# A change to a kernel

A Trainium2 kernel in Tile. Each change is traced through the code before it is run; then its result is given, and at the end why.

## The inputs

From the reference program:

~~~python
kernel_name = 'mk_conv_attn_hybrid_d2_conv_nchw128_c3f0bf'
~~~

The reference program's inputs, by name, type and shape:

~~~text
x: float32 [4, 128, 64, 64]
L0_conv_Wq: float32 [2, 4, 32, 128]
L0_conv_Wk: float32 [2, 4, 32, 128]
L0_conv_Wv: float32 [2, 4, 32, 128]
L0_conv_Wo: float32 [2, 4, 128, 32]
L0_conv_cpe_w: float32 [128, 1, 3, 3]
L0_conv_cpe_b: float32 [128]
L0_conv_ln_g: float32 [1, 128, 1, 1]
L0_conv_ln_b: float32 [1, 128, 1, 1]
L1_attn_W: float32 [384, 128]
L1_attn_b: float32 [384]
L1_ffn_W: float32 [128, 128]
L1_ffn_V: float32 [128, 128]
L1_ffn_gamma: float32 [128]
L1_ffn_beta: float32 [128]
~~~

## The kernel

This version passes the check below. Parts that the changes do not touch are left out, as marked.

~~~python
import math
from contextlib import ExitStack
import concourse.bass as bass
import concourse.tile as tile
from concourse import mybir
from concourse.masks import make_identity
from concourse._compat import with_exitstack
F32 = mybir.dt.float32
BF16 = mybir.dt.bfloat16
AF = mybir.ActivationFunctionType
ALU = mybir.AluOpType
AX = mybir.AxisListType
PSUM = bass.MemoryType.PSUM
ENGINES = [getattr(mybir.EngineType, e) for e in ("PE", "DVE", "Activation", "Pool", "SP")]
P = 128
B, H, W = 4, 64, 64
T = H * W
WS = 16
NB = H // WS
WT = WS * WS
BR, HEADS, HD = 2, 4, 32
KR = 2
BLOCKS = ((0, 6, 0), (6, 10, 4), (10, 16, 8))
BAND = WS * W
NCH = BAND // P
BIG = 1.0e30
LAM = 0.5
SEGS = 128
SEG = T // SEGS
NH = 2 * NB
HSEGS = SEGS // NH
WARM = 11
TOL = 5e-7
TINY, HUGE = 1e-30, 1e30
QROWS = 4
NQT = WS // QROWS
QT = QROWS * WS
QKEY0 = (0, 2, 6, 8)
@with_exitstack
def conv_attn_hybrid(ctx: ExitStack, tc: tile.TileContext, ins: dict, out: bass.AP):
    nc = tc.nc
    fast = ExitStack()
    const = fast.enter_context(tc.tile_pool(name="const", bufs=1))
    dram = fast.enter_context(tc.tile_pool(name="dram", bufs=1, space=bass.MemoryType.DRAM))
    dram4 = fast.enter_context(tc.tile_pool(name="dram4", bufs=4, space=bass.MemoryType.DRAM))
    resd = [dram.tile([P, 2 * NB, BAND // 2], F32, name=f"resd{b}") for b in range(B)]
    def loaded(name, shape, dt=F32, src=None, eng=None):
        t = const.tile(shape, dt, name=name)
        (eng or nc.sync).dma_start(t, ins[name] if src is None else src)
        return t
    ident = const.tile([P, P], F32, name="ident")
    make_identity(nc, ident)
    ones = const.tile([P, P], F32, name="ones")
    nc.vector.memset(ones, 1.0)
    zeros = const.tile([P, P], BF16, name="zeros")
    nc.vector.memset(zeros, 0.0)
    causal = const.tile([P, P], F32, name="causal")
    nc.vector.memset(causal, 1.0)
    nc.gpsimd.affine_select(
        out=causal,
        in_=causal,
        compare_op=ALU.is_ge,
        fill=0.0,
        base=0,
        pattern=[[1, P]],
        channel_multiplier=-1,
    )
    mhalf = const.tile([P, NCH], F32, name="mhalf")
    nc.vector.memset(mhalf, -0.5)
    main, layer0 = ExitStack(), ExitStack()
    p1, p2, p3, px, p6 = (
        main.enter_context(tc.tile_pool(name=name, bufs=bufs, side="right"))
        for name, bufs in (("p1", 1), ("p2", 2), ("p3", 3), ("px", 3), ("p6", 6))
    )
    a1 = layer0.enter_context(tc.tile_pool(name="a1", bufs=1))
    a2 = layer0.enter_context(tc.tile_pool(name="a2", bufs=2))
    ps = main.enter_context(tc.tile_pool(name="ps", bufs=8, space=PSUM))
# ... lines 78 to 80 left out
    def load_head(n):
        b, wi = bands[n]
        heads[n] = a1.tile([P, P], F32, tag="head", name="head")
        nc.sync.dma_start(heads[n], ins["xt"][b, wi, :, 0, :])
    def load(n, pieces=1):
        b, wi = bands[n]
        xin[n] = p3.tile([P, NCH, P], F32, tag="xin", name="xin")
        for k in range(pieces):
            js = slice(k * NCH // pieces, (k + 1) * NCH // pieces)
            nc.sync.dma_start(xin[n][:, js, :], ins["xt"][b, wi, :, js, :])
    load(0, 2)
    load_head(1)
# ... lines 93 to 105 left out
    ab = loaded("ab", [P, 3])
    abv = loaded("abv", [P, P], src=ins["abv"].partition_broadcast(P))
    fwT = loaded("fwT", [P, P])
    fvT = loaded("fvT", [P, P])
    gamma = loaded("gamma", [P, 1])
    beta = loaded("beta", [P, 1])
    ab1 = const.tile([P, 2], F32, name="ab1")
    def prepare():
        rect = math.sqrt(1.0 + LAM * LAM * (BR - 1))
        nc.vector.tensor_scalar(woT[:, 0], woT[:, 0], 1.0 / rect, None, ALU.mult)
        nc.vector.tensor_scalar(woT[:, 1], woT[:, 1], LAM / rect, None, ALU.mult)
        nc.vector.tensor_scalar(ab1, ab[:, :2], 1.0, None, ALU.add)
    dmax = const.tile([P, 16], F32, name="dmax")
    nc.vector.memset(dmax, 1.0)
    dmin = const.tile([P, 16], F32, name="dmin")
    nc.vector.memset(dmin, 1.0)
    v1s = []
    for i in range(2):
        t = const.tile([P, 4, P + 1], F32, name=f"v1_{i}")
        nc.vector.memset(t, 1.0)
        v1s.append(t)
    stats = const.tile([P, B * T // 512, 6], F32, name="stats")
    wx = const.tile([P, B, NH, SEG, HSEGS], F32, name="wx")
    def here():
        return len(nc.cur_bb.bb.instructions)
    first = here()
    def in_order(first):
        before = {}
        for ins in nc.cur_bb.bb.instructions[first:]:
            if ins.engine in ENGINES:
                if ins.engine in before:
                    tc.add_manual_dep(
# ... lines 138 to 145 left out
    def bank():
        return ps.tile([P, 512], F32, tag="bank", name="bank")
    def run(g):
        for _ in g:
            pass
    scale = HD ** -0.5
    def measured(pieces, eps, factors=False):
        n = len(pieces)
        st = p6.tile([P, 4, 6], F32, tag="st", name="st")
        mv = p6.tile([P, 4, 2], F32, tag="mv", name="mv")
        for j, piece in enumerate(pieces):
            nc.vector.bn_stats(st[:, j, :], piece)
        for j in range(n):
            nc.vector.bn_aggr(mv[:, j, :], st[:, j, :])
        if factors:
            both = p6.tile([P, 2, 4], F32, tag="both", name="both")
            rs = both[:, 0, :]
        else:
            rs = p6.tile([P, 4], F32, tag="rs", name="rs")
        nc.gpsimd.tensor_scalar(rs[:, :n], mv[:, :n, 1], eps, 1.0, ALU.add, ALU.mult)
        nc.gpsimd.tensor_tensor(rs[:, :n], rs[:, :n], mhalf[:, :n], ALU.pow)
        if factors:
            nc.gpsimd.tensor_tensor(both[:, 1, :n], mv[:, :n, 0], rs[:, :n], ALU.mult)
            return both
        return pieces, mv, rs
    def normed(found, tiles, tag):
        pieces, mv, rs = found
        xn = tiles.tile([P, 4, P], F32, tag=tag, name=tag)
        for j, piece in enumerate(pieces):
            nc.vector.tensor_scalar(
                xn[:, j, :], piece, mv[:, j, 0:1], rs[:, j : j + 1], ALU.subtract, ALU.mult
            )
        return xn
    def turned(xn, j0, n):
        tps = bank()
        for j in range(n):
            nc.tensor.transpose(tps[:, j * P : (j + 1) * P], xn[:, j0 + j, :], ident)
        return tps
    ypads = {}
    y2s = {}
    def padded(n):
        if n not in ypads:
            ypads[n] = a2.tile([P, WS + 2, W + 2], F32, tag="ypad", name="ypad")
        return ypads[n]
    def edges(n):
        y, wi = ypads[n], bands[n][1]
        below = wi < NB - 1
        ks = slice(1, WS + 1 + below)
        nc.gpsimd.tensor_copy(y[:, ks, 0:1], y[:, ks, 1:2])
        nc.gpsimd.tensor_copy(y[:, ks, W + 1 :], y[:, ks, W : W + 1])
        if wi == 0:
            nc.gpsimd.tensor_copy(y[:, 0, :], y[:, 1, :])
        if below:
            nc.gpsimd.tensor_copy(padded(n + 1)[:, 0, :], y[:, WS, :])
        else:
            nc.gpsimd.tensor_copy(y[:, WS + 1, :], y[:, WS, :])
    class Group:
        def __init__(self, n, j0, j1):
            self.n, self.j0, self.j1, self.k = n, j0, j1, j1 - j0
        def measure(self):
            b, wi = bands[self.n]
            pieces = [
                xin[self.n][:, j, :] if j < NCH else heads.pop(self.n + 1)
                for j in range(self.j0, self.j1)
            ]
            self.both = measured(pieces, 1e-6, True)
            self.small = self.k == 1
            if self.small:
                self.x = a1.tile([P, P], F32, tag="xfs", name="xfs")
            else:
                self.x = a2.tile([P, 4, P], F32, tag="xf", name="xf").rearrange("p j t -> p (j t)")
            nc.sync.dma_start(
                self.x[:, : self.k * P], ins["xc"][b, wi, :, self.j0 * P : self.j1 * P]
            )
        def send(self):
            self.there = dram4.tile([2, P, self.k], F32, tag=f"both_d{self.k}", name="both_d")
            nc.sync.dma_start(self.there.rearrange("f p j -> p f j"), self.both[:, :, : self.k])
        def spread(self):
            self.all = (a1 if self.small else a2).tile(
                [P, 2, P if self.small else 4 * P], F32, tag=f"all{self.small}", name="all"
            )
            nc.sync.dma_start(
                self.all[:, :, : self.k * P],
                self.there.rearrange("f p j -> f (p j)").partition_broadcast(P),
            )
        def scale(self):
            x = self.x[:, : self.k * P]
            nc.gpsimd.tensor_tensor(x, x, self.all[:, 0, : self.k * P], ALU.mult)
            nc.gpsimd.tensor_tensor(x, x, self.all[:, 1, : self.k * P], ALU.subtract)
        def evict(self):
            x = self.x[:, : self.k * P].rearrange("c (r w j) -> c j r w", r=2, w=W)
            def rows(dst, src):
                nc.scalar.activation(
                    dst[:, :, 1 : W + 1].rearrange("c (j r) w -> c j r w", r=src.shape[2]),
                    src,
                    AF.Identity,
                    bias=ln_b,
                    scale=ln_g,
                )
            y, k = padded(self.n), min(self.j1, NCH) - self.j0
            if k:
                rows(y[:, 2 * self.j0 + 1 : 2 * (self.j0 + k) + 1, :], x[:, :k])
# ... lines 248 to 250 left out
    def norm_rows(n):
        b, wi = bands[n]
        y = padded(n)
        below = wi < NB - 1
        first, end = (0 if wi == 0 else 1), NCH + below
        def evict(dst, src):
            nc.scalar.activation(dst, src, AF.Identity, bias=ln_b, scale=ln_g)
        groups = [(0, 4), (4, 8), (8, 9)] if wi == 0 else [(1, 5), (5, end)]
        found, xn = {}, {}
        def measure(g):
            if g < len(groups):
                pieces = [
                    xin[n][:, j, :] if j < NCH else heads.pop(n + 1) for j in range(*groups[g])
                ]
                found[g] = measured(pieces, 1e-6)
        def scale(g):
            if g < len(groups):
                xn[g] = normed(found.pop(g), a2, "xf")
        def turn(g):
            j0, j1 = groups[g]
            rows = turned(xn.pop(g), 0, j1 - j0)[:, : (j1 - j0) * P]
            rows = rows.rearrange("p (r w) -> p r w", w=W)
            k1 = min(2 * j1 + 1, WS + 2)
            evict(y[:, 2 * j0 + 1 : k1, 1 : W + 1], rows[:, : k1 - 2 * j0 - 1, :])
            if j1 > NCH:
                evict(padded(n + 1)[:, 1:3, 1 : W + 1], rows[:, 2 * (NCH - j0) :, :])
        measure(0)
        yield
        measure(1)
        yield
        scale(0)
        yield
        for g in range(len(groups)):
            turn(g)
            scale(g + 1)
            measure(g + 2)
            yield
        edges(n)
    def taps(y2, y, c0, width, each):
        for tap in range(9):
            dy, dx = divmod(tap, 3)
            src = y[:, dy : dy + WS, c0 + dx : c0 + dx + width]
            if tap == 0:
                nc.scalar.activation(y2, src, AF.Identity, bias=cpe_b, scale=cpe_w[:, 0:1])
            else:
                nc.vector.scalar_tensor_tensor(y2, src, cpe_w[:, tap : tap + 1], y2, ALU.mult, ALU.add)
            if tap % each == 0:
                yield
    diag = wx[:, B - 1].rearrange("p n s k -> p (n s k)")[:, : 9 * P]
    diag = diag.rearrange("p (t c) -> p t c", c=P)
    def multiply_first(wj):
        half, k = divmod(wj, 2)
        if k == 0:
            y2s[0, half] = a2.tile([P, 2, WT], F32, tag="y2w", name="y2w")
        y = ypads.pop(0) if wj == NB - 1 else ypads[0]
        cps = bank()[:, :WT]
        for tap in range(9):
            dy, dx = divmod(tap, 3)
            src = y[:, dy : dy + WS, wj * WS + dx : wj * WS + dx + WS]
            nc.tensor.matmul(cps, diag[:, tap, :], src, start=tap == 0, stop=tap == 8)
            if tap == 3:
                yield
        nc.scalar.activation(y2s[0, half][:, k, :], cps, AF.Identity, bias=cpe_b)
    def convolve_first(wj):
        half, k = divmod(wj, 2)
        if k == 0:
            y2s[0, half] = a2.tile([P, 2, WT], F32, tag="y2w", name="y2w")
        y2 = y2s[0, half][:, k, :].rearrange("p (r c) -> p r c", c=WS)
        run(taps(y2, ypads[0], wj * WS, WS, 8))
    def convolve(n, half):
        y = ypads[n] if half == 0 else ypads.pop(n)
        y2 = a1.tile([P, WS, 2 * WS], F32, tag="y2", name="y2")
        yield from taps(y2, y, half * 2 * WS, 2 * WS, 1)
        y2w = a2.tile([P, 2, WT], F32, tag="y2w", name="y2w")
        nc.scalar.copy(
            y2w.rearrange("p n (r c) -> p n r c", c=WS),
            y2.rearrange("p r (n c) -> p n r c", c=WS),
        )
        y2s[n, half] = y2w
    def window_inputs(w, n, wj):
        y2 = y2s[n, wj // 2][:, wj % 2, :]
        for name, wT in (("q", wqT), ("k", wkT)):
# ... lines 333 to 341 left out
            w[name] = a1.tile([P, BR * WT], F32, tag=name, name=name)
            nc.scalar.copy(w[name], pps)
            yield
        vps = bank()
        v_sb = a2.tile([P, 3, BR * P], F32, tag="v_sb", name="v_sb")
        for e in range(2):
# ... lines 348 to 353 left out
            )
        nc.scalar.copy(v_sb[:, 0::2, :], vps.rearrange("p (e t) -> p e t", e=2))
        nc.sync.dma_start(v_sb[:64, 1, :], v_sb[64:, 0, :])
        nc.sync.dma_start(v_sb[64:, 1, :], v_sb[:64, 2, :])
        w["v"] = v_sb
        yield
    pieces = [(br, n) for br in range(BR) for n in range(len(BLOCKS))]
    def spans(br, n):
        r0, r1, key0 = BLOCKS[n]
        return slice(br * WT + r0 * WS, br * WT + r1 * WS), br * WT + key0 * WS
    def logits(w):
# ... lines 365 to 368 left out
        for br, n in pieces:
            cols, k0 = spans(br, n)
            for h in range(HEADS):
                rows = slice(h * HD, (h + 1) * HD)
                nc.tensor.matmul(
                    sps[h][:, cols],
                    w["k"][rows, k0 : k0 + P],
                    w["q"][rows, cols],
                    start=False,
                    stop=(br, n) == pieces[-1],
                )
        for h in range(HEADS):
            es = a2.tile([P, BR * WT], F32, tag=f"es{h}", name=f"es{h}")
            nc.scalar.activation(es, sps[h], AF.Exp, scale=scale)
            w["es", h] = es
    def sums(w):
        dps = bank()
        for h in range(HEADS):
            rows = slice(h * HD, (h + 1) * HD)
            nc.tensor.matmul(dps[rows], ones[:, :HD], w["es", h], start=True, stop=True)
        den = a1.tile([P, BR * WT], F32, tag="den", name="den")
        nc.scalar.copy(den, dps)
        w["dc"] = a2.tile([P, 16], F32, tag="dc", name="dc")
        nc.sync.dma_start(w["dc"], den[::HD, :])
    def inverses(w):
        dc = w["dc"]
        nc.vector.tensor_tensor(dc, dc, pad_c, ALU.add)
        rc = a2.tile([P, 16], F32, tag="rc", name="rc")
        nc.vector.reciprocal(rc, dc)
        nc.vector.tensor_tensor(dmax, dmax, dc, ALU.max)
        nc.vector.tensor_tensor(dmin, dmin, dc, ALU.min)
        rd = dram4.tile([HEADS, BR * WT], F32, tag="rd", name="rd")
        nc.sync.dma_start(rd.rearrange("h (a e) -> (h a) e", e=16), rc)
        w["rd"] = rd
    def to_rows(w):
        w["rden"] = a1.tile([P, BR * WT], F32, tag="rden", name="rden")
        nc.sync.dma_start(w["rden"], w["rd"].unsqueeze(1).to_broadcast([HEADS, HD, BR * WT]))
    def weighted(w):
        ops = bank()
# ... lines 408 to 419 left out
        w["o"] = a1.tile([P, BR * WT], F32, tag="o_sb", name="o_sb")
        nc.scalar.copy(w["o"], ops)
    oTs = {}
    def scaled(n, wj, w):
        if wj == 0:
            oTs[n] = p1.tile([P, BR, WS, W], F32, tag="oT", name="oT")
        nc.gpsimd.tensor_tensor(
            oTs[n][:, :, :, wj * WS : (wj + 1) * WS],
            w["o"].rearrange("p (a r c) -> p a r c", a=BR, c=WS),
            w["rden"].rearrange("p (a r c) -> p a r c", a=BR, c=WS),
            ALU.mult,
        )
    states = {}
    class Half:
        def __init__(self, n, s):
            self.n, self.s = n, s
            self.b, self.hb = bands[n][0], 2 * bands[n][1] + s
    def output0(h):
        oT = oTs[h.n].rearrange("p a r c -> p a (r c)")
        h.x = px.tile([P, 4, P], F32, tag="x1", name="x1")
# ... lines 440 to 452 left out
            yps.rearrange("p (j c) -> p j c", c=P),
            xin[h.n][:, 4 * h.s : 4 * h.s + 4, :],
            ALU.add,
        )
        if h.s == 1:
            del oTs[h.n], xin[h.n]
    def measure(h):
        h.found = measured([h.x[:, j, :] for j in range(4)], 1e-5)
    def norm(h):
        h.xn = normed(h.found, p3, "xn")
    def turn(h):
        h.xl = p2.tile([P, 512], F32, tag="xl", name="xl")
        nc.scalar.copy(h.xl, turned(h.xn, 0, 4))
    def feature(h, m):
        zps = bank()
        nc.tensor.matmul(zps, awT[:, m * P : (m + 1) * P], h.xl, start=True, stop=True)
        low = p2.tile([P, 512], F32, tag="low", name="low")
        nc.scalar.activation(low, zps, AF.Exp, bias=ab[:, m : m + 1])
        f = p2.tile([P, 512], F32, tag=f"f{m}", name=f"f{m}")
        nc.vector.tensor_scalar(low, low, 1.0, None, ALU.min)
        nc.vector.scalar_tensor_tensor(f, zps, ab1[:, m : m + 1], low, ALU.add, ALU.max)
        return f
    def queries(h):
        h.qT = feature(h, 0)
    def keys(h):
        h.kT = feature(h, 1)
    def values(h):
        vvps = bank()
        for j in range(4):
            nc.tensor.matmul(
                vvps[:, j * P : (j + 1) * P],
                h.xl[:, j * P : (j + 1) * P],
                awT[:, 2 * P :],
                start=True,
# ... lines 487 to 495 left out
    def turn_keys(h):
        tps = bank()
        for j in range(4):
            nc.tensor.transpose(tps[:, j * P : (j + 1) * P], h.kT[:, j * P : (j + 1) * P], ident)
        h.k1 = p2.tile([P, 512], F32, tag="k1", name="k1")
        nc.scalar.copy(h.k1, tps)
    def scores(h):
        aps = bank()
        for j in range(4):
            c = slice(j * P, (j + 1) * P)
            nc.tensor.matmul(aps[:, c], h.kT[:, c], h.qT[:, c], start=True, stop=True)
        h.aT = p2.tile([P, 4, P], F32, tag="aT", name="aT")
        nc.vector.tensor_tensor(
            h.aT,
            aps.rearrange("p (j d) -> p j d", d=P),
            causal.unsqueeze(1).to_broadcast([P, 4, P]),
            ALU.mult,
        )
    def accumulate(h):
        h.states = [states.get(h.b)]
        count = 4 - (h.hb == NH - 1)
        for e in range(2):
            dps = bank()
            ds = [dps[:, i * (P + 1) : (i + 1) * (P + 1)] for i in range(min(2, count - 2 * e))]
            for i, d in enumerate(ds):
                j = 2 * e + i
                nc.tensor.matmul(
                    d, h.k1[:, j * P : (j + 1) * P], h.v1[:, j, :], start=True, stop=True
                )
            for d in ds:
                new = p6.tile([P, P + 1], F32, tag="state", name="state")
                if h.states[-1] is None:
                    nc.vector.tensor_copy(new, d)
                else:
                    nc.vector.tensor_tensor(new, h.states[-1], d, ALU.add)
                h.states.append(new)
        states[h.b] = h.states[-1]
    def attend(h, e):
# ... lines 534 to 544 left out
                    start=False,
                    stop=True,
                )
        rd = p3.tile([P, 2, 1], F32, tag="rd", name="rd")
        nc.vector.tensor_scalar(rd, nv[:, :, P:], 1e-6, None, ALU.add)
        nc.vector.reciprocal(rd, rd)
        for i in range(2):
            x = h.x[:, 2 * e + i, :]
            nc.vector.scalar_tensor_tensor(x, nv[:, i, :P], rd[:, i, :], x, ALU.mult, ALU.add)
    def keep(h):
        rs = p1.tile([P, SEG, HSEGS], F32, tag="rs_o", name="rs_o")
        nc.scalar.copy(rs, turned(h.x, 0, 4).rearrange("p (k s) -> p s k", s=SEG))
        nc.sync.dma_start(resd[h.b][:, h.hb], rs.rearrange("p s k -> p (s k)"))
    def turn_last(h):
        h.xl = p2.tile([P, 512], F32, tag="xl2", name="xl2")
        nc.scalar.copy(h.xl, turned(h.xn, 0, 4))
    def product(h):
        wps = bank()
        nc.tensor.matmul(wps, fwT, h.xl, start=True, stop=True)
        nc.scalar.copy(wx[:, h.b, h.hb], wps.rearrange("p (k s) -> p s k", s=SEG))
        nc.vector.bn_stats(
            stats[:, h.b * NH + h.hb, :], wx[:, h.b, h.hb].rearrange("p s k -> p (s k)")
        )
    def layer1(n, last):
        a, c = Half(n, 0), Half(n, 1)
        y, z = last
        order = [
            (keep, z), None,
            (norm, z), (product, y), None,
            (output0, a), (measure, a), None,
            (turn_last, z), None,
            (norm, a), (output0, c), (measure, c), None,
            (turn, a), None,
            (product, z), (norm, c), None,
            (queries, a), None,
            (keys, a), None,
            (turn, c), None,
            (values, a), None,
            (queries, c), None,
            (scores, a), None,
            (keys, c), None,
            (turn_keys, a), None,
            (values, c), None,
            (accumulate, a), None,
            (turn_keys, c), None,
            (attend, a, 0), None,
            (attend, a, 1), (measure, a), None,
            (scores, c), (keep, a), None,
            (accumulate, c), (norm, a), None,
            (attend, c, 0), None,
            (turn_last, a), (attend, c, 1), (measure, c), None,
        ]
        for what in order:
            if what is None:
                yield
            elif what[1] is not None:
                what[0](*what[1:])
        halves[n] = a, c
    halves = {}
    def layer1_end(y, z):
        norm(z)
        product(y)
        yield
        keep(z)
        turn_last(z)
        yield
        product(z)
    places = [(n, wj) for n in range(len(bands)) for wj in range(NB)]
    def front():
        steps = [[] for _ in range(24 + 21 * len(bands))]
        def at(k, do, *args):
            steps[max(k, 0)].append((do, *args))
        for n in range(1, len(bands)):
            k0, k1 = (0 if n == 1 else 24 + 21 * (n - 2)), 24 + 21 * (n - 2)
            wi = bands[n][1]
            cuts = [(0, 4), (4, 8), (8, 9)] if wi == 0 else [(1, 5), (5, NCH + (wi < NB - 1))]
            for e, (j0, j1) in enumerate(cuts):
                g = Group(n, j0, j1)
                at(k0 - 1 + e, g.measure)
                at(k0 + 1 + e, g.send)
                at(k0 + 3 + e, g.spread)
                at(k0 + 6 + min(e, 1), g.scale)
                at(k0 + 8 + min(e, 1), g.evict)
            at(k0 + 9, edges, n)
            for half, ks in enumerate(
                (
                    (10, 10, 11, 12, 13, 14, 15, 15, 16, 16),
                    (17, 17, 18, 19, 19, 22, 23, 24, 25, 25),
                )
            ):
                for e, k in enumerate(ks):
                    at((k0 if half == 0 else k1) + k, tap_of, n, half, e)
        for step in steps:
            for do, *args in step:
                do(*args)
            yield
    convolved = {}
    def tap_of(n, half, e):
        if e == 0:
            convolved[n, half] = convolve(n, half)
        next(convolved[n, half], None)
    nc.vector.tensor_scalar(cpe_w[:, 4:5], cpe_w[:, 4:5], 1.0, None, ALU.add)
    for tap in range(9):
        nc.scalar.activation(diag[:, tap, :], ident, AF.Copy, scale=cpe_w[:, tap : tap + 1])
    run(norm_rows(0))
    load_head(2)
# ... lines 651 to 659 left out
    def between(i, gap):
        next(behind, None)
        if i < len(places) and (i == 0 or i % NB or gap in (0, 2, 4)):
            next(ahead, None)
    for i in range(len(places) + 2):
        inside, after = i < len(places), 1 <= i <= len(places)
        if inside:
            n, wj = places[i]
            logits(windows[i])
        if 2 <= i:
            m, wjm = places[i - 2]
            if wjm == NB - 1:
                run(behind)
                behind = layer1(m, halves.pop(m - 1, (None, None)))
        between(i, 0)
        if after:
            to_rows(windows[i - 1])
        if inside and wj == 2:
            if n + 3 < len(bands) and bands[n + 2][1] < NB - 1:
                load_head(n + 3)
            if n + 2 < len(bands):
                load(n + 2)
        between(i, 1)
        if after:
# ... lines 684 to 699 left out
        if i == len(places):
            layer0.close()
            early = fast.enter_context(tc.tile_pool(name="early", bufs=1))
            res = early.tile([P, B - 1, NH, SEG, HSEGS], F32, name="res")
            for b in range(B - 1):
                nc.sync.dma_start(res[:, b].rearrange("p n s k -> p n (s k)"), resd[b])
        run(inputs)
        if inside:
# ... lines 708 to 713 left out
    sp = fast.enter_context(tc.tile_pool(name="sp", bufs=1))
    rec = ExitStack()
    ring = rec.enter_context(tc.tile_pool(name="ring", bufs=3))
    ZBUFS = 3
    ps_r = rec.enter_context(tc.tile_pool(name="ps_r", bufs=ZBUFS, space=PSUM))
    ps_m = rec.enter_context(tc.tile_pool(name="ps_m2", bufs=1, space=PSUM))
    late = sp.tile([P, NH, SEG, HSEGS], F32, name="late")
    for n0 in (0, NH // 2):
        ns = slice(n0, n0 + NH // 2)
        nc.sync.dma_start(late[:, ns].rearrange("p n s k -> p n (s k)"), resd[B - 1][:, ns])
    mv = sp.tile([P, 2], F32, name="mv")
    nc.vector.bn_aggr(mv, stats.rearrange("p n s -> p (n s)"))
    sc = sp.tile([P, 1], F32, name="sc")
# ... lines 727 to 729 left out
    shift = sp.tile([P, 1], F32, name="shift")
    nc.vector.tensor_tensor(shift, mv[:, 0:1], sc, ALU.mult)
    nc.vector.tensor_tensor(shift, beta, shift, ALU.subtract)
    rounds = [(s, False) for s in range(SEG - WARM + 1, SEG)] + [(s, True) for s in range(SEG)]
    COLS = B * SEGS
    GC = COLS // 2
    seeds = {}
    def seed(k, g):
        if 2 * k < len(rounds):
            s = rounds[2 * k][0]
            seeds[k, g] = ps_r.tile([P, 2, GC], F32, tag=f"z{g}", name=f"z{g}")
            nc.vector.tensor_scalar(
                seeds[k, g].rearrange("p r (m k) -> p r m k", k=HSEGS),
                wx[:, 2 * g : 2 * g + 2, :, s : s + 2, :].rearrange("p b n s k -> p s (b n) k"),
                sc,
                shift,
                ALU.mult,
                ALU.add,
            )
    idle = sp.tile([P, 1], F32, name="idle")
    nc.scalar.activation(idle, ones[:, :1], AF.Sigmoid)
    for _ in range(ZBUFS):
        for g in range(2):
            bk = ps_r.tile([P, COLS], F32, tag=f"z{g}", name=f"z{g}")
# ... lines 754 to 756 left out
    warm = sp.tile([P, B, SEGS + 1], F32, name="warm")
    nc.gpsimd.memset(warm[:, :, 0:1], 0.0)
    halves = [(0, GC), (GC, COLS)]
    last = ring.tile([P, COLS], F32, tag="ys", name="ys", bufs=6)
    for c0, c1 in halves:
        nc.scalar.activation(
            last[:, c0:c1].rearrange("p (m k) -> p m k", k=HSEGS),
            wx[:, c0 // SEGS : c1 // SEGS, :, SEG - WARM, :].rearrange("p b n k -> p (b n) k"),
            AF.Sigmoid,
            bias=shift,
            scale=sc,
        )
    first = here()
# ... lines 770 to 772 left out
    for r, (s, counts) in enumerate(rounds):
        seed(r // 2 + ZBUFS - 1, r % 2)
        moved, were_moved = rounds[r] == (SEG - 1, False), rounds[r] == (0, True)
        ys = None if moved else ring.tile([P, COLS], F32, tag="ys", name="ys", bufs=6)
        for g, (c0, c1) in enumerate(halves):
            b = slice(c0 // SEGS, c1 // SEGS)
            z = seeds[r // 2, g][:, r % 2, :]
            nc.tensor.matmul(
                z,
                fvT,
                warm[:, b, :SEGS] if were_moved else last[:, c0:c1],
                start=False,
                stop=True,
                skip_group_check=True,
            )
            if moved:
                nc.scalar.activation(
                    warm[:, b, 1:], z.rearrange("p (b k) -> p b k", k=SEGS), AF.Sigmoid
                )
            else:
                nc.scalar.activation(ys[:, c0:c1], z, AF.Sigmoid)
        if not moved:
            last = ys
        if counts:
            ot = ring.tile([P, COLS], F32, tag="ot", name="ot", bufs=8)
            x = res[:, :, :, s, :].rearrange("p b n k -> p (b n) k"), late[:, :, s, :]
            for eng, x, m0, m1 in ((nc.gpsimd, x[0], 0, 24), (nc.vector, x[1], 24, 32)):
                eng.tensor_tensor(
                    ot.rearrange("p (m k) -> p m k", k=HSEGS)[:, m0:m1],
                    x,
                    ys.rearrange("p (m k) -> p m k", k=HSEGS)[:, m0:m1],
                    ALU.add,
                )
            nc.sync.dma_start(out[s].rearrange("p b k -> p (b k)"), ot)
    NG = 4
    okc = sp.tile([P, NG + 1], F32, name="okc")
    d = sp.tile([P, COLS], F32, name="d")
    for i, (b0, b1) in enumerate(((0, 2), (2, B))):
        end = last[:, b0 * SEGS : b1 * SEGS].rearrange("p (b k) -> p b k", k=SEGS)
        for k, (side, op) in enumerate(((ALU.add, ALU.is_ge), (ALU.subtract, ALU.is_le))):
            nc.vector.scalar_tensor_tensor(
                d[:, b0 * SEGS : b1 * SEGS].rearrange("p (b k) -> p b k", k=SEGS),
# ... lines 815 to 825 left out
    okp = ps_m.tile([P, 512], F32, tag="bank", name="bank")
    nc.tensor.matmul(okp[:1, : NG + 1], ones[:, :1], okc, start=True, stop=True)
    oks = sp.tile([1, 1], F32, name="oks")
    nc.vector.tensor_reduce(oks, okp[:1, : NG + 1], AX.X, ALU.add)
    bad = sp.tile([1, 1], mybir.dt.int32, name="bad")
# ... lines 831 to 838 left out
def general(ctx: ExitStack, tc: tile.TileContext, ins: dict, out: bass.AP):
    nc = tc.nc
    const = ctx.enter_context(tc.tile_pool(name="gconst", bufs=1))
    ident = const.tile([P, P], F32, name="ident")
    make_identity(nc, ident)
    ident16 = const.tile([P, P], BF16, name="ident16")
    nc.vector.tensor_copy(ident16, ident)
    ones = const.tile([P, P], F32, name="ones")
    nc.vector.memset(ones, 1.0)
    mean_col = const.tile([P, 1], F32, name="mean_col")
    nc.vector.memset(mean_col, 1.0 / P)
    center = const.tile([P, P], F32, name="center")
    nc.vector.tensor_scalar(center, ident, -1.0 / P, None, ALU.add)
    causal = const.tile([P, P], F32, name="causal")
    nc.vector.memset(causal, 1.0)
# ... lines 854 to 862 left out
    eps6 = const.tile([P, 1], F32, name="eps6")
    nc.vector.memset(eps6, 1e-6)
    eps5 = const.tile([P, 1], F32, name="eps5")
    nc.vector.memset(eps5, 1e-5)
    def loaded(name, shape, dt=F32, src=None, eng=None):
        t = const.tile(shape, dt, name=name)
        (eng or nc.sync).dma_start(t, ins[name] if src is None else src)
        return t
    wqT = loaded("wqT", [P, BR * P])
    wkT = loaded("wkT", [P, BR * P])
    wvT = loaded("wvT", [P, BR * P])
    ln_b = loaded("ln_b", [P, 1])
    ln_g = loaded("ln_g", [P, P], src=ins["ln_g"].rearrange("p o -> (p o)").partition_broadcast(P))
    cpe_w = loaded("cpe_w", [P, 9])
    cpe_b = loaded("cpe_b", [P, 1])
    band = const.tile([P, NQT, 4, P], BF16, name="band")
# ... lines 879 to 884 left out
    ab = loaded("ab", [P, 3], eng=nc.scalar)
    abv = loaded("abv", [P, P], src=ins["abv"].partition_broadcast(P), eng=nc.scalar)
    fwT = loaded("fwT", [P, P], eng=nc.scalar)
    fvT = loaded("fvT", [P, P], eng=nc.scalar)
    gamma = loaded("gamma", [P, 1], eng=nc.scalar)
# ... lines 890 to 895 left out
    for i in range(2):
        t = const.tile([P, BR, NQT, HEADS, QT], F32, name=f"qbd{i}")
        nc.gpsimd.memset(t, 0.0)
        qbd.append(t)
    res = const.tile([P, B, T], F32, name="res")
    rs3 = const.tile([P, B, T // P], F32, name="rs3")
    stats = const.tile([P, B * T // 512, 6], F32, name="stats")
    awTc = const.tile([P, 3 * P], F32, name="awTc")
    fwTc = const.tile([P, P], F32, name="fwTc")
    fwc = const.tile([P, P], F32, name="fwc")
    main = ExitStack()
    p2 = main.enter_context(tc.tile_pool(name="g_p2", bufs=2))
    p3 = main.enter_context(tc.tile_pool(name="g_p3", bufs=3))
    ps_s = main.enter_context(tc.tile_pool(name="g_ps_s", bufs=2, space=PSUM))
    ps_t = main.enter_context(tc.tile_pool(name="g_ps_t", bufs=2, space=PSUM))
    ps_m = main.enter_context(tc.tile_pool(name="g_ps_m", bufs=4, space=PSUM))
    def bank(pool=ps_m, tag="bank"):
        return pool.tile([P, 512], F32, tag=tag, name=tag)
    wps = bank()
    nc.tensor.matmul(wps[:, : 3 * P], center, awT, start=True, stop=True)
    nc.vector.tensor_copy(awTc, wps[:, : 3 * P])
    wps = bank()
    nc.tensor.matmul(wps[:, :P], center, fwT, start=True, stop=True)
    nc.tensor.matmul(wps[:, P : 2 * P], fwT, center, start=True, stop=True)
    nc.vector.tensor_copy(fwTc, wps[:, :P])
    nc.vector.tensor_copy(fwc, wps[:, P : 2 * P])
    def spread(rstd, n, rows, pool):
        diag = pool.tile([P, 512], F32, tag="diag", name="diag")
        for j in range(n):
            nc.gpsimd.tensor_scalar(
                diag[:, j * P : (j + 1) * P], ident, rstd[j], 1.0, ALU.mult, ALU.mult
            )
        bc = bank()
        nc.tensor.matmul(bc[:, : n * P], rows, diag[:, : n * P], start=True, stop=True)
        return bc
    def rstd_of(vps, rstd, n, eps):
        std = p2.tile([P, 16], F32, tag="std", name="std")
        nc.scalar.activation(std[:, :n], vps[:, :n], AF.Sqrt, bias=eps)
        nc.vector.reciprocal(rstd, std[:, :n])
    def variance(vps, at, src, n, keep=None):
        cps = bank()
        nc.tensor.matmul(cps[:, : n * P], center, src, start=True, stop=True)
        if keep is not None:
            nc.vector.tensor_copy(keep, cps[:, : n * P])
        sq = p2.tile([P, 512], F32, tag="sq", name="sq")
        nc.scalar.activation(sq[:, : n * P], cps[:, : n * P], AF.Square)
        for j in range(n):
            nc.tensor.matmul(
# ... lines 944 to 949 left out
    def norm_band(b, wi):
        x_t = p2.tile([P, WS + 2, W], F32, tag="x_t", name="x_t")
# ... lines 952 to 959 left out
        ypad = p2.tile([P, WS + 2, W + 2], F32, tag="ypad", name="ypad")
        vps = bank()
        xc = p2.tile([P, 3, 384], F32, tag="xc", name="xc")
        for g in range(3):
            variance(vps, 3 * g, xf[:, g * 384 : (g + 1) * 384], 3, keep=xc[:, g, :])
        rstd = p2.tile([P, 16], F32, tag="rstd", name="rstd")
# ... lines 966 to 980 left out
    scale = HD ** -0.5
    def window_inputs(wj, ypad, qb):
        y2 = p2.tile([P, WT], F32, tag="y2", name="y2")
# ... lines 984 to 1010 left out
        k_sb = p2.tile([P, BR, WT], F32, tag="k_sb", name="k_sb")
        nc.scalar.copy(k_sb.rearrange("p a t -> p (a t)"), kps)
        v_sb = p2.tile([P, NQT, BR * P], F32, tag="v_sb", name="v_sb")
        for half in range(2):
# ... lines 1015 to 1021 left out
        den = p2.tile([P, NQT, 4], F32, tag="den", name="den")
        nm = p2.tile([P, NQT, 4], F32, tag="nm", name="nm")
        return dict(qb=qb, k_sb=k_sb, v_sb=v_sb, den=den, nm=nm, attnT=[])
    def attend(w, a):
        k0 = QKEY0[a] * WS
# ... lines 1027 to 1040 left out
        mx = p3.tile([P, 4], F32, tag="mx", name="mx")
# ... lines 1042 to 1045 left out
        es = p3.tile([P, 4, P], F32, tag="es", name="es")
# ... lines 1047 to 1056 left out
    def turn(w, es):
        tps = bank(ps_t, "tps")
        for i in range(4):
            nc.tensor.transpose(tps[:, i * P : (i + 1) * P], es[:, i, :], ident)
        at = p3.tile([P, 4, P], F32, tag="at", name="at", bufs=5)
        nc.vector.tensor_copy(at.rearrange("p i q -> p (i q)"), tps)
        w["attnT"].append(at)
    def window_output(b, wi, wj, x_t, w):
        den, nm, v_sb, attnT = w["den"], w["nm"], w["v_sb"], w["attnT"]
        e0 = p2.tile([P, NQT, 4], F32, tag="e0", name="e0")
# ... lines 1067 to 1072 left out
        for half in range(2):
# ... lines 1074 to 1086 left out
            o_sb = p2.tile([P, 8, HD], F32, tag="o_sb", name="o_sb")
# ... lines 1088 to 1103 left out
        oT = p2.tile([P, 2, NQT, QT], F32, tag="oT", name="oT")
# ... lines 1105 to 1122 left out
    def linear_attention(b, wi):
# ... lines 1124 to 1128 left out
        rstd = p2.tile([P, 16], F32, tag="rstd", name="rstd")
        rstd_of(vps, rstd[:, :8], 8, eps5)
        yield
        for s in range(2):
# ... lines 1133 to 1135 left out
            xl = p2.tile([P, 512], F32, tag="xl", name="xl")
            nc.vector.tensor_tensor(xl, tok, bc, ALU.mult)
            qk = []
            for m in range(2):
                zps = bank()
                nc.tensor.matmul(zps, awTc[:, m * P : (m + 1) * P], xl, start=True, stop=True)
                low = p2.tile([P, 512], F32, tag="low", name="low")
                nc.vector.tensor_scalar(low, zps, ab[:, m : m + 1], 0.0, ALU.add, ALU.min)
                f = p2.tile([P, 512], F32, tag=f"f{m}", name=f"f{m}")
# ... lines 1145 to 1150 left out
            v1 = p2.tile([P, 4, P + 1], F32, tag="v1", name="v1")
# ... lines 1152 to 1171 left out
            k1 = p2.tile([P, 512], F32, tag="k1", name="k1")
# ... lines 1173 to 1177 left out
            aT = p2.tile([P, 4, P], F32, tag="aT", name="aT")
# ... lines 1179 to 1186 left out
            for j in range(4):
# ... lines 1188 to 1196 left out
                new = p2.tile([P, P + 1], F32, tag="state", name="state")
# ... lines 1198 to 1202 left out
                rd = p3.tile([P, 1], F32, tag="rd", name="rd")
                nc.vector.tensor_scalar(rd, nps[:, P : P + 1], 1e-6, None, ALU.add)
                nc.vector.reciprocal(rd, rd)
                yt = p2.tile([P, P], F32, tag="yt", name="yt")
# ... lines 1207 to 1217 left out
        for s in range(2):
# ... lines 1219 to 1221 left out
            xl = p2.tile([P, 512], F32, tag="xl", name="xl")
# ... lines 1223 to 1229 left out
    normed = {0: norm_band(*bands[0])}
# ... lines 1231 to 1260 left out
    sp = ctx.enter_context(tc.tile_pool(name="g_sp", bufs=2))
    ps_r = ctx.enter_context(tc.tile_pool(name="g_ps_r", bufs=2, space=PSUM))
    ps_m = ctx.enter_context(tc.tile_pool(name="ps_m2", bufs=2, space=PSUM))
    mv = sp.tile([P, 2], F32, name="mv")
    nc.vector.bn_aggr(mv, stats.rearrange("p n s -> p (n s)"))
    sc = sp.tile([P, 1], F32, name="sc")
# ... lines 1267 to 1269 left out
    shift = const.tile([P, 1], F32, name="shift")
# ... lines 1271 to 1273 left out
    wps = ps_m.tile([P, 512], F32, tag="bank", name="bank")
    nc.tensor.transpose(wps[:, :P], fwc, ident)
    fws = const.tile([P, P], F32, name="fws")
    nc.vector.tensor_copy(fws, wps[:, :P])
    NB = T // P
    def inputs_of(tb):
        diag = sp.tile([P, 512], F32, tag="diag", name="diag")
# ... lines 1281 to 1289 left out
        bc = ps_m.tile([P, 512], F32, tag="bank", name="bank")
        nc.tensor.matmul(bc, ones, diag, start=True, stop=True)
        xl = sp.tile([P, P, B], F32, tag="xl", name="xl")
# ... lines 1293 to 1299 left out
        rps = ps_r.tile([P, P, B], F32, tag="rps", name="rps")
# ... lines 1301 to 1311 left out
    for tb in range(NB):
# ... lines 1313 to 1315 left out
        ys = sp.tile([P, P, B], F32, tag="ys", name="ys", bufs=3)
# ... lines 1317 to 1323 left out
        ot = sp.tile([P, B, SEG, P // SEG], F32, tag="ot", name="ot")
# ... lines 1325 to 1350 left out
def _masks():
# ... lines 1352 to 1368 left out
    return keys.reshape(P, P), queries.reshape(P, BR * WT), np.tile(pad.reshape(HD, 16), (HEADS, 1))
def kernel(**inputs):
# ... lines 1371 to 1374 left out
    def get(name):
        return np.asarray(inputs[name])
# ... lines 1377 to 1419 left out
    for name, a in arrays.items():
        a = np.ascontiguousarray(a)
        sent[f"in_{name}"] = a
        ins[name] = nc.dram_tensor(
            f"in_{name}", a.shape, mybir.dt.from_np(a.dtype), kind="ExternalInput"
        ).ap()
    out = nc.dram_tensor("out_0", (SEG, P, B, SEGS), F32, kind="ExternalOutput").ap()
# ... lines 1427 to 1431 left out
~~~

## The check

Each version is built for the chip and then run in the instruction-level simulator with its race detector on. The run must end, and the outputs must be finite and agree with the reference within bounds. A version can fail by a data race, a semaphore race, a deadlock, NaN or inf, wrong values, a read of memory that it has not written, or a refusal by the build. The simulator fills memory that was never written with NaN and refuses most reads of bytes that still belong to an earlier tile. Tile gives a tile its slot at its first write; tiles of one tag take their slots in the order in which the code first writes them, while other ready work may be reordered; a deadlock over slots is found when the kernel is built.

## Change 1, to the kernel above

~~~diff
--- before.py
+++ after.py
@@ -65,6 +65,8 @@
         pattern=[[1, P]],
         channel_multiplier=-1,
     )
+    center = const.tile([P, P], F32, name="center")
+    nc.vector.tensor_scalar(center, ident, -1.0 / P, None, ALU.add)
     mhalf = const.tile([P, NCH], F32, name="mhalf")
     nc.vector.memset(mhalf, -0.5)
     main, layer0 = ExitStack(), ExitStack()
@@ -115,6 +117,10 @@
         nc.vector.tensor_scalar(woT[:, 0], woT[:, 0], 1.0 / rect, None, ALU.mult)
         nc.vector.tensor_scalar(woT[:, 1], woT[:, 1], LAM / rect, None, ALU.mult)
         nc.vector.tensor_scalar(ab1, ab[:, :2], 1.0, None, ALU.add)
+    def centre(w):
+        cps = bank()[:, : w.shape[1]]
+        nc.tensor.matmul(cps, center, w, start=True, stop=True)
+        nc.vector.tensor_copy(w, cps)
     dmax = const.tile([P, 16], F32, name="dmax")
     nc.vector.memset(dmax, 1.0)
     dmin = const.tile([P, 16], F32, name="dmin")
@@ -459,7 +465,7 @@
     def measure(h):
         h.found = measured([h.x[:, j, :] for j in range(4)], 1e-5)
     def norm(h):
-        h.xn = normed(h.found, p3, "xn")
+        h.xn = normed(h.found, p2, "xn")
     def turn(h):
         h.xl = p2.tile([P, 512], F32, tag="xl", name="xl")
         nc.scalar.copy(h.xl, turned(h.xn, 0, 4))
@@ -551,17 +557,26 @@
         for i in range(2):
             x = h.x[:, 2 * e + i, :]
             nc.vector.scalar_tensor_tensor(x, nv[:, i, :P], rd[:, i, :], x, ALU.mult, ALU.add)
+    def send(h):
+        h.there = dram4.tile([P, 4], F32, tag="rs_d", name="rs_d")
+        nc.sync.dma_start(h.there, h.found[2])
+    def spread(h):
+        h.rs = p2.tile([P, 512], F32, tag="rs_b", name="rs_b")
+        nc.sync.dma_start(h.rs, h.there.rearrange("p j -> (p j)").partition_broadcast(P))
     def keep(h):
-        rs = p1.tile([P, SEG, HSEGS], F32, tag="rs_o", name="rs_o")
-        nc.scalar.copy(rs, turned(h.x, 0, 4).rearrange("p (k s) -> p s k", s=SEG))
-        nc.sync.dma_start(resd[h.b][:, h.hb], rs.rearrange("p s k -> p (s k)"))
-    def turn_last(h):
-        h.xl = p2.tile([P, 512], F32, tag="xl2", name="xl2")
-        nc.scalar.copy(h.xl, turned(h.xn, 0, 4))
+        h.xs = p2.tile([P, SEG, HSEGS], F32, tag="rs_o", name="rs_o")
+        nc.scalar.copy(h.xs, turned(h.x, 0, 4).rearrange("p (k s) -> p s k", s=SEG))
+        nc.sync.dma_start(resd[h.b][:, h.hb], h.xs.rearrange("p s k -> p (s k)"))
     def product(h):
         wps = bank()
-        nc.tensor.matmul(wps, fwT, h.xl, start=True, stop=True)
-        nc.scalar.copy(wx[:, h.b, h.hb], wps.rearrange("p (k s) -> p s k", s=SEG))
+        nc.tensor.matmul(wps, fwT, h.xs.rearrange("p s k -> p (s k)"), start=True, stop=True)
+        n = P // SEG
+        nc.vector.tensor_tensor(
+            wx[:, h.b, h.hb].rearrange("p s (j n) -> p s j n", n=n),
+            wps.rearrange("p (s j n) -> p s j n", n=n, j=4),
+            h.rs.rearrange("p (n s j) -> p s j n", n=n, j=4),
+            ALU.mult,
+        )
         nc.vector.bn_stats(
             stats[:, h.b * NH + h.hb, :], wx[:, h.b, h.hb].rearrange("p s k -> p (s k)")
         )
@@ -569,17 +584,17 @@
         a, c = Half(n, 0), Half(n, 1)
         y, z = last
         order = [
-            (keep, z), None,
-            (norm, z), (product, y), None,
-            (output0, a), (measure, a), None,
-            (turn_last, z), None,
-            (norm, a), (output0, c), (measure, c), None,
+            (keep, z), (spread, y), None,
+            None,
+            (output0, a), (measure, a), (send, z), None,
+            (product, y), None,
+            (norm, a), (output0, c), (measure, c), (spread, z), None,
             (turn, a), None,
-            (product, z), (norm, c), None,
+            (norm, c), None,
             (queries, a), None,
             (keys, a), None,
             (turn, c), None,
-            (values, a), None,
+            (product, z), (values, a), None,
             (queries, c), None,
             (scores, a), None,
             (keys, c), None,
@@ -590,9 +605,9 @@
             (attend, a, 0), None,
             (attend, a, 1), (measure, a), None,
             (scores, c), (keep, a), None,
-            (accumulate, c), (norm, a), None,
-            (attend, c, 0), None,
-            (turn_last, a), (attend, c, 1), (measure, c), None,
+            (accumulate, c), None,
+            (attend, c, 0), (send, a), None,
+            (attend, c, 1), (measure, c), None,
         ]
         for what in order:
             if what is None:
@@ -602,38 +617,36 @@
         halves[n] = a, c
     halves = {}
     def layer1_end(y, z):
-        norm(z)
+        keep(z)
+        spread(y)
+        yield
+        send(z)
         product(y)
-        yield
-        keep(z)
-        turn_last(z)
+        spread(z)
         yield
         product(z)
     places = [(n, wj) for n in range(len(bands)) for wj in range(NB)]
     def front():
         steps = [[] for _ in range(24 + 21 * len(bands))]
         def at(k, do, *args):
-            steps[max(k, 0)].append((do, *args))
+            steps[k].append((do, *args))
         for n in range(1, len(bands)):
-            k0, k1 = (0 if n == 1 else 24 + 21 * (n - 2)), 24 + 21 * (n - 2)
+            k0, k1 = (6 if n == 1 else 24 + 21 * (n - 2)), 24 + 21 * (n - 2)
             wi = bands[n][1]
             cuts = [(0, 4), (4, 8), (8, 9)] if wi == 0 else [(1, 5), (5, NCH + (wi < NB - 1))]
             for e, (j0, j1) in enumerate(cuts):
                 g = Group(n, j0, j1)
-                at(k0 - 1 + e, g.measure)
-                at(k0 + 1 + e, g.send)
-                at(k0 + 3 + e, g.spread)
-                at(k0 + 6 + min(e, 1), g.scale)
-                at(k0 + 8 + min(e, 1), g.evict)
-            at(k0 + 9, edges, n)
-            for half, ks in enumerate(
-                (
-                    (10, 10, 11, 12, 13, 14, 15, 15, 16, 16),
-                    (17, 17, 18, 19, 19, 22, 23, 24, 25, 25),
-                )
-            ):
-                for e, k in enumerate(ks):
-                    at((k0 if half == 0 else k1) + k, tap_of, n, half, e)
+                at(k0 - 6 + e, g.measure)
+                at(k0 - 4 + e, g.send)
+                at(k0 - 2 + e, g.spread)
+                at(k0 + 1 + min(e, 1), g.scale)
+                at(k0 + 3 + min(e, 1), g.evict)
+            at(k0 + 4, edges, n)
+            left = (5, 5, 6, 6, 7, 7, 8, 9, 10, 11) if n == 1 else range(5, 15)
+            right = (15, 15, 16, 17, 18, 19, 20, 22, 24, 24)
+            for half, k, ks in ((0, k0, left), (1, k1, right)):
+                for e, off in enumerate(ks):
+                    at(k + off, tap_of, n, half, e)
         for step in steps:
             for do, *args in step:
                 do(*args)
@@ -671,6 +684,8 @@
             if wjm == NB - 1:
                 run(behind)
                 behind = layer1(m, halves.pop(m - 1, (None, None)))
+        if i == 2:
+            centre(fwT)
         between(i, 0)
         if after:
             to_rows(windows[i - 1])
~~~

### Trace

1. The diff, hunk by hunk.
- `center`: new const tile [P,P] F32, 512 bytes per partition, equal to `ident` minus 1/128.
- `centre(w)`: one PSUM bank, a matmul, and a copy back over `w`.
- `norm`: tag "xn" moves from p3 to p2 (3 slots to 2).
- New `send`/`spread`: DRAM tag "rs_d" (dram4) and SBUF tag "rs_b" (p2). `keep` stores `h.xs`, tag "rs_o", p1 to p2. `turn_last` and tag "xl2" are removed. `product` multiplies raw `xs` by centred `fwT`, then scales by `h.rs`.
- The orders of `layer1` and `layer1_end` change.
- `front`: offsets change and the clamp `max(k, 0)` is removed.
- The loop calls `centre(fwT)` at i == 2.

2. Does the centring give the same product? `matmul(cps, center, w)` gives center.T @ fwT. `center` is symmetric with entries I - 1/128, so each output column loses its mean over input channels. Then fwT'.T @ x equals fwT.T @ (x - mean), and the per-token rstd can be applied afterwards. Both matmul operands are F32 in SBUF, and the output is 128 columns of one bank. The VectorE copy reads PSUM and writes SBUF. The algebra holds.

3. Is `fwT` centred once and in time? `layer1(0)` is created at i-2 = 3, i.e. i = 5, and its `last` is (None, None). The first real `product` comes with band 1. The call at i == 2 happens once and is traced before every such read. `general` loads its own `fwT` from the input. Apart from `centre` itself, among the printed lines only `product` reads this tile.

4. Index order in `product`. SEG = 32, HSEGS = 16, n = 128//32 = 4. Token t = 128j + 32n + s, so k = 4j + n, and `xs` places it at 16s + 4j + n. The view "p (s j n)" of `wps` matches. `there` is [P,4], flattened as 4p + j with p = 32n + s, giving 128n + 4s + j, which is "(n s j)". Example: s=5, j=2, n=3 is token 357; `xs` column 91; `rs` column 384+20+2 = 406, which is partition 101, piece 2; 256+101 = 357. It matches. The operands are [128,32,4,4], with one PSUM and one SBUF input, output to SBUF: legal for VectorE.

5. Which `found` does `send` read? `measure(h)` runs twice. For a, the second is with `attend, a, 1`, and `send, a` comes three yields later. For c, the second is the last row, and `send, z` is in the next band's third row, with one `measure, a` between. The tile stays live until `send` reads it, and tag "rs" has 6 slots, so the `measure` between takes another one. `found[2]` is rs = (var+eps)^-0.5, [P,4], fully written since n = 4. Closed.

6. DRAM round trip. `spread(y)` follows the previous band's `send, a`; `spread, z` is two rows after `send, z`. Tile tracks the DRAM tile, so the second DMA waits on the first's completion. The Trainium skill says two DMAs on one queue are not ordered by the queue; here the wait comes from the dependency on `there`. `layer1_end` traces `send(z)` before `spread(z)` as well, and `spread(y)` before `product(y)`.

7. Slots of p2.
- "rs_o": keep(a), then keep(z) in the next band's row 1; product(y) in row 4, product(z) in row 11; the next keep(a) is much later. Two are live at most.
- "rs_b": spread(y) row 1, read row 4; spread(z) row 5, read row 11. Two slots suffice.
- "xn": norm(a) row 5, turn(a) row 6, norm(c) row 7, turn(c) row 10. Two suffice; norm(z) is gone.
- "x1" (3 slots): z's last read is keep(z) in row 1, ahead of output0(a) and output0(c).

8. `front` without the clamp. n=1: k0=6, k1=3; the lowest index is k0-6 = 0. n=2: k0=24, measure at 18. Last n=15: k0=297, last tap 321, list length 360. No negative index occurs.

9. Are the inputs loaded before the earlier measure? The printed constants and 21-step spacing suggest six gaps per window, three at i%4 == 0 (but six at i = 0). Then i=2 covers 12..17 and i=3 covers 18..23. n=2 measures at 18 and 19; `load(2)` and `load_head(3)` are traced at i=2. n=4 measures at 60..62 in i=11; `load(4)` and `load_head(5)` are at i=10. Each is traced first.

10. "ypad" has two slots: could padded(n+2) be written while convolve(n,1) still reads? The right half's last tap is k+24, i.e. the next band's k0+3. padded(n+2) is first written by the last group's evict at that k0+4. n=1: last read 27, write 28. n=3: last read 69; padded(4) starts at 69 in the slot of ypad 2, last read at 48; padded(5) at 70. The order holds by one step.

11. "y2" has one slot: left n=1 takes 11..17, right 18..27; left n=2 29..38, right 39..48. No interleaving. Each half has ten offsets, matching nine yields plus the final copy. Left n=1 ends at 17 (was 16), still in i=2, while band 1's first window belongs to i=4. For n=2 both halves finish earlier (38 against 40, 48 against 49). The "y2w" slot wanted at 38 held (1,0), used by windows 4 and 5. The deciding `window_inputs` call site is left out.

12. "xf": groups are first written at k0-6, after the former band's evicts at k0_prev+4. "xfs" and "allTrue" are used only for wi == 0. The small group spreads at k0 and scales at k0+2. Good.

13. Space. Removed: one xn slot 2048, xl2 4096, p1 rs_o 2048 = 8192. Added: rs_b 4096, p2 rs_o 4096 = 8192. Net is `center`, 512 bytes. A rough total, with the const tiles in left-out lines allowed for, comes near 207 KiB of about 208; those lines are not printed, so an exact sum cannot be formed. The swap looks balanced; a risk of refusal remains.

14. Weighing. No printed line shows a wrong index, a missing writer or a slot cycle. The riskiest new access is `h.rs` in `product`, closed by the `"p (n s j) -> p s j n"` view matching `(p j)`, and by `spread` preceding it. The tightest slot reuse is "ypad", closed by 24 = 21 + 3 < 21 + 4. The remaining doubt is the 512 bytes in a nearly full SBUF. The forecast is a pass.

Verdict before the run: it passes the check (chance of passing: 80 in 100).

### Result

The version passed the check. It also gave the right result on a Trainium2 chip.

## Why change 1 passed

A near version deadlocked:

~~~text
DeadlockException: Deadlock detected!
Tile y2_689 (needed by I-690, InstActivation from kernel.py::300) is waiting for a slot of tag 'y2' (without tag= or offset=, a tile's tag is its name) of pool 'a1' (bufs=1); all of that tag's slots are held by y2_530.
If the tiles on a line above must be live at the same time, raise bufs= for their tag or give some of them another tag.
  line 1441, in kernel: with tile.TileContext(nc) as tc:
~~~

From that version to this one:

~~~diff
--- before.py
+++ after.py
@@ -643,5 +643,6 @@
                 at(k0 + 3 + min(e, 1), g.evict)
             at(k0 + 4, edges, n)
-            left, right = range(5, 15), (15, 15, 16, 17, 18, 19, 20, 22, 24, 24)
+            left = (5, 5, 6, 6, 7, 7, 8, 9, 10, 11) if n == 1 else range(5, 15)
+            right = (15, 15, 16, 17, 18, 19, 20, 22, 24, 24)
             for half, k, ks in ((0, k0, left), (1, k1, right)):
                 for e, off in enumerate(ks):
~~~

Tag `y2` in pool `a1` has one slot and `in_order` keeps each engine's instructions in the order traced, so band 1's left half must be fully traced before its right half starts. Band 1 is special: `k0` is 6 but `k1` is 3. The line `left = (5, 5, 6, 6, 7, 7, 8, 9, 10, 11) if n == 1 else range(5, 15)` puts the left half at steps 11 to 17. The right half starts at 3 + 15 = 18.

The near version used `range(5, 15)` there too, so the left half ran at 11 to 20. At step 18 the right half's `tap == 0` activation wanted a new `y2`. The left half still had its last tap (19) and its `nc.scalar.copy` (20) to come. The new tile's first write waits for the old tile's release, and that release needs a copy traced later on the same engine. With `in_order` keeping that engine's instructions in the order traced, that is the reported cycle. `y2_530` is likely band 1's left tile and `y2_689` its right one; the message gives the tag, the pool and an InstActivation from line 300, which by the printed line counts is the `tap == 0` activation in `taps`, but it does not name the band or the half.

For other bands `k0` equals `k1`, so the left half ends at offset 14 and the right starts at 15. The deciding rule, one slot held until its last reader on an engine kept in traced order, comes from the message, from `a1` having `bufs=1` and from `in_order`. The near version yielded no program, so nothing of it reached a chip.

The trace in hindsight. The forecast was right. Step 11 decided it: "left n=1 takes 11..17, right 18..27". All ten offsets of each half recount correctly. Step 14 is false in "The tightest slot reuse is "ypad"": `y2` has the same margin, one step (17 to 18 in band 1, 38 to 39 in band 2), as `ypad` has (27 to 28), and the near version broke at `y2`. Step 13's "near 207 KiB" was a guess without a printed sum; the pass settles that the build found room, and its balance of 8192 bytes each way recounts correctly. Step 9 rested partly on left-out gap calls, and step 10 on the left-out end of `evict`; step 11 left the `window_inputs` call site open. The passing result settles these for this version.

To carry over. When a change re-times interleaved generators that share a one-slot tag, compute for each band, above all one whose two halves use different bases, the last step of the old tile and the first write of the new one.
